# A change to a kernel

A Trainium2 kernel in Tile. Each change is traced through the code before it is run; then its result is given, and at the end why.

## The inputs

From the reference program:

~~~python
kernel_name = 'mk_prb_d1_jaxref_r4_2cd30c'
def setup_inputs(seed: int=0):
    np.random.seed(seed)
    _w = jnp.asarray
    def _L0_attn_setup():
        import jax, jax.numpy as jnp
        import numpy as np
        NUM_HEADS = 16
        HIDDEN = 256
        HEAD_DIM = HIDDEN // NUM_HEADS
        B, L = (1, 512)
        key = jax.random.key(seed)
        ks = jax.random.split(key, 5)
        scale = 1.0 / np.sqrt(HIDDEN)
        x = jax.random.normal(ks[0], (B, L, HIDDEN), dtype=jnp.float32)
        Wq = jax.random.normal(ks[1], (HIDDEN, HIDDEN), dtype=jnp.float32) * scale
        Wk = jax.random.normal(ks[2], (HIDDEN, HIDDEN), dtype=jnp.float32) * scale
        Wv = jax.random.normal(ks[3], (HIDDEN, HIDDEN), dtype=jnp.float32) * scale
        Wo = jax.random.normal(ks[4], (HIDDEN, HIDDEN), dtype=jnp.float32) * scale
        return {'x': x, 'Wq': Wq, 'Wk': Wk, 'Wv': Wv, 'Wo': Wo}
    _L0_attn_in = _L0_attn_setup()
    def _L0_ffn_setup():
        import jax, jax.numpy as jnp
        import numpy as np
        B, S, H, I, E, TOP_K = (1, 512, 256, 512, 8, 2)
        key = jax.random.key(seed)
        ks = jax.random.split(key, 6)
        x = jax.random.normal(ks[0], (B, S, H), dtype=jnp.float32)
        Wr = jax.random.normal(ks[1], (H, E), dtype=jnp.float32) * (1.0 / np.sqrt(H))
        br = jnp.zeros((E,), dtype=jnp.float32)
        W1 = jax.random.normal(ks[2], (E, H, I), dtype=jnp.float32) * (1.0 / np.sqrt(H))
        W3 = jax.random.normal(ks[3], (E, H, I), dtype=jnp.float32) * (1.0 / np.sqrt(H))
        W2 = jax.random.normal(ks[4], (E, I, H), dtype=jnp.float32) * (1.0 / np.sqrt(I))
        return {'x': x, 'Wr': Wr, 'br': br, 'W1': W1, 'W3': W3, 'W2': W2}
    _L0_ffn_in = _L0_ffn_setup()
    _d = {'L0_attn_x': _L0_attn_in['x'], 'L0_attn_Wq': _L0_attn_in['Wq'], 'L0_attn_Wk': _L0_attn_in['Wk'], 'L0_attn_Wv': _L0_attn_in['Wv'], 'L0_attn_Wo': _L0_attn_in['Wo'], 'L0_ffn_Wr': _L0_ffn_in['Wr'], 'L0_ffn_br': _L0_ffn_in['br'], 'L0_ffn_W1': _L0_ffn_in['W1'], 'L0_ffn_W3': _L0_ffn_in['W3'], 'L0_ffn_W2': _L0_ffn_in['W2']}
    _x0 = _d['L0_attn_x']
    _d['L0_attn_x'] = jax.random.normal(jax.random.fold_in(jax.random.key(seed), 1), (8, 1024, 256), dtype=_x0.dtype)
    del _x0
    return _d
~~~

## The kernel

This version passes the check below. Parts that the changes do not touch are left out, as marked.

~~~python
from contextlib import ExitStack
import concourse.bass as bass
import concourse.tile as tile
from concourse import mybir
from concourse._compat import with_exitstack
from concourse.masks import make_identity
F32 = mybir.dt.float32
I32 = mybir.dt.int32
BF16 = mybir.dt.bfloat16
U16 = mybir.dt.uint16
AF = mybir.ActivationFunctionType
ALU = mybir.AluOpType
AX = mybir.AxisListType
P = 128
HEADS = 16
HD = 16
HALF = P // HD
# ... lines 18 to 21 left out
def tile_attention_moe(
    ctx: ExitStack,
    tc: tile.TileContext,
    x: bass.AP,
    wqT: bass.AP,
    wkT: bass.AP,
    wvT: bass.AP,
    woT: bass.AP,
    wr: bass.AP,
    br: bass.AP,
    w1: bass.AP,
    w3: bass.AP,
    w2: bass.AP,
    out: bass.AP,
):
    nc = tc.nc
    B, L, H = x.shape
    E, _, I = w1.shape
    KC = H // P
    IC = I // P
    TB = 512
    NCH = TB // P
    N = B * L
    NBLK = N // TB
    BLK_PER_SEQ = L // TB
    NT = N // P
    NS = 2 * NT
    assert NS == P
    NF = NS + E - 1
    FB = 4
    FT = FB * NCH
    N1 = (2 * FT * P - E * (P - 1) + P - 1) // P
    N2 = NF - N1
    NR = 3
    NM = NF - NR
    assert N2 <= P and N1 <= 32 and 2 * FT * N1 + 32 <= KC * TB
# ... lines 58 to 64 stand in the diff
    dram = ctx.enter_context(tc.tile_pool(name="dram", bufs=1, space=bass.MemoryType.DRAM))
    one = ctx.enter_context(tc.tile_pool(name="one", bufs=1))
    two = ctx.enter_context(tc.tile_pool(name="two", bufs=2))
    three = ctx.enter_context(tc.tile_pool(name="three", bufs=3))
    masked = ctx.enter_context(tc.tile_pool(name="masked", bufs=6))
    ps_mm = ctx.enter_context(tc.tile_pool(name="ps_mm", bufs=4, space=bass.MemoryType.PSUM))
    ps_y = ctx.enter_context(tc.tile_pool(name="ps_y", bufs=2, space=bass.MemoryType.PSUM))
    ps_t = ctx.enter_context(tc.tile_pool(name="ps_t", bufs=2, space=bass.MemoryType.PSUM))
    f_one = ctx.enter_context(tc.tile_pool(name="f_one", bufs=1))
    f_two = ctx.enter_context(tc.tile_pool(name="f_two", bufs=2))
# ... lines 75 to 77 left out
    e_one = early.enter_context(tc.tile_pool(name="e_one", bufs=1))
    e_two = early.enter_context(tc.tile_pool(name="e_two", bufs=2))
    acc_d = dram.tile([FT * P, H], F32, name="acc_d")
    xnT_d = dram.tile([NBLK, P, KC * TB], F32, name="xnT_d")
    tab_d = [
        dram.tile([n, 3], F32, name=f"tab{b}_d") for b, n in enumerate((2 * FT * P, 1 + NS * P))
    ]
    acc_f = acc_d.rearrange("(t c p) h -> t p c h", p=P, c=NCH)
    x_rows = x.flatten_outer_dims()
    out_rows = out.flatten_outer_dims()
    in_order = tc.keep_in_program_order
# ... lines 89 to 98 stand in the diff
    wq_sb = const.tile([P, KC, H], F32, name="wq_sb")
    wkv_sb = const.tile([P, KC, 2, H], F32, name="wkv_sb")
    wo_sb = const.tile([P, KC, H], F32, name="wo_sb")
    wr_sb = const.tile([P, KC, 32], F32, name="wr_sb")
    br_sb = const.tile([P, E], F32, name="br_sb")
    nc.vector.memset(wr_sb, 0.0)
    in_order(nc.sync.dma_start(out=wr_sb[:, :, 0:E], in_=wr.rearrange("(k p) e -> p k e", p=P)))
    in_order(nc.sync.dma_start(out=br_sb, in_=br.partition_broadcast(P)))
    in_order(nc.sync.dma_start(out=wq_sb, in_=wqT.rearrange("(k p) o -> p k o", p=P)))
    for a, w in enumerate((wkT, wvT)):
        in_order(
            nc.sync.dma_start(out=wkv_sb[:, :, a, :], in_=w.rearrange("(k p) o -> p k o", p=P))
        )
    w2_sb = const.tile([P, E * IC * H], F32, name="w2_sb")
    for t in range(FB, FB + 2):
        load_x(t, nc.sync)
    ident = const.tile([P, P], F32, name="ident")
    make_identity(nc, ident)
    causal = const.tile([P, P], F32, name="causal")
    nc.gpsimd.memset(causal, 1.0)
    nc.gpsimd.affine_select(
        out=causal, in_=causal, pattern=[[1, P]], compare_op=ALU.is_ge,
        fill=0.0, base=0, channel_multiplier=-1,
    )
    before = const.tile([P, P], F32, name="before")
    nc.gpsimd.memset(before, 1.0)
    nc.gpsimd.affine_select(
        out=before, in_=before, pattern=[[1, P]], compare_op=ALU.is_ge,
        fill=0.0, base=-1, channel_multiplier=-1,
    )
    ones = const.tile([P, P], F32, name="ones")
    nc.gpsimd.memset(ones, 1.0)
    own = const.tile([P, HALF], F32, name="own")
    nc.gpsimd.memset(own, 1.0)
    nc.gpsimd.affine_select(
        out=own, in_=own, pattern=[[-HD, HALF]], compare_op=ALU.is_ge,
        fill=0.0, base=0, channel_multiplier=1,
    )
    nc.gpsimd.affine_select(
        out=own, in_=own, pattern=[[HD, HALF]], compare_op=ALU.is_ge,
# ... lines 139 to 147 left out
    cols = iota("cols", P, 1, 0, 0)
# ... lines 149 to 151 left out
    tab = f_one.tile([P, NS, 3], F32, name="tab")
    number1 = const.tile([P, 2 * FT], F32, name="number1")
    nc.gpsimd.iota(
        number1, pattern=[[1, 2 * FT]], base=1, channel_multiplier=2 * FT,
        allow_small_or_imprecise_dtypes=True,
    )
    from_end = iota("from_end", NT, 1, -NT, 0)
    count = f_one.tile([P, E, 1], F32, name="count")
# ... lines 160 to 163 left out
    from_last = const.tile([P, FT], F32, name="from_last")
    nc.gpsimd.iota(
        from_last, pattern=[[-1, FT]], base=-1 - FT, channel_multiplier=-2 * FT,
        allow_small_or_imprecise_dtypes=True,
    )
    warm = const.tile([P, 1], F32, name="warm")
# ... lines 170 to 174 left out
    def small_constants():
        nc.vector.tensor_reduce(
            fold, ident.rearrange("p (g r) -> p r g", r=32), op=ALU.add, axis=AX.X
        )
        yield
        nc.vector.tensor_reduce(
            par, own.rearrange("p (r a) -> p a r", a=2), op=ALU.add, axis=AX.X
        )
        yield
        nc.vector.tensor_copy(
            heads.rearrange("p (h d) -> p h d", d=HD),
            own.unsqueeze(2).to_broadcast([P, HALF, HD]),
# ... lines 187 to 200 stand in the diff
    turned = {}
    turned_first = []
    kept = {}
    def first_moments(t):
        less, rstd = (tab[:, t * NCH : (t + 1) * NCH, w] for w in (1, 2))
        st = f_two.tile([P, NCH, 6], F32, tag="st", name="st")
        mv = f_two.tile([P, NCH, 2], F32, tag="mv", name="mv")
        for c in range(NCH + 1):
            if c < NCH:
# ... lines 210 to 216 stand in the diff
        nc.gpsimd.tensor_tensor(rstd, v, neg_half, ALU.pow)
        yield
        nc.vector.scalar_tensor_tensor(less, mv[:, :, 0], -1.0, rstd, ALU.mult, ALU.mult)
        yield
    def moments(t, n):
        def small(name, *shape, dtype=F32):
            return f_two.tile([P, n * NCH, *shape], dtype, tag=name, name=name)
        less, rstd = (tab[:, t * NCH : (t + n) * NCH, w] for w in (1, 2))
        st = small("st", 6)
        mv = small("mv", 2)
        for c in range(n * NCH):
            nc.vector.bn_stats(st[:, c, :], xbs[t + c // NCH][:, c % NCH, :])
            nc.vector.bn_aggr(mv[:, c, :], st[:, c, :])
        v = small("v")
        nc.vector.tensor_scalar(v, mv[:, :, 1], EPS_NORM, None, ALU.add)
        half = small("half")
        nc.vector.tensor_scalar(half, v, -0.5, None, ALU.mult)
        bits = small("bits", dtype=I32)
        nc.vector.tensor_scalar(bits, v.bitcast(I32), 1, None, ALU.arith_shift_right)
        nc.vector.tensor_scalar(bits, bits, -1.0, float(0x5F3759DF), ALU.mult, ALU.add)
        y = bits.bitcast(F32)
        for i in range(4):
            sq = small("sq")
            nc.vector.tensor_tensor(sq, y, y, ALU.mult)
            nc.vector.tensor_tensor(sq, sq, half, ALU.mult)
            y_new = small(f"y{i % 2}") if i < 3 else rstd
            nc.vector.scalar_tensor_tensor(y_new, sq, 1.5, y, ALU.add, ALU.mult)
            y = y_new
        yield
        nc.vector.scalar_tensor_tensor(less, mv[:, :, 0], -1.0, rstd, ALU.mult, ALU.mult)
        yield
    def normalise(t):
        xb = xbs.pop(t)
        less, rstd = (tab[:, t * NCH : (t + 1) * NCH, w] for w in (1, 2))
        for c in range(NCH):
            if t < FB and (c % 2 == 0 or t == FB - 1):
                nc.vector.tensor_scalar(
                    xb[:, c, :], xb[:, c, :], rstd[:, c : c + 1], less[:, c : c + 1],
                    ALU.mult, ALU.add,
                )
            else:
                nc.scalar.activation(
                    xb[:, c, :], xb[:, c, :], AF.Identity, bias=less[:, c : c + 1],
                    scale=rstd[:, c : c + 1],
                )
        scaled[t] = xb
    def turn(t):
# ... lines 264 to 268 left out
        for k in range(KC):
            tp = ps_t.tile([P, TB], F32, tag="t", name="tp")
            for c in range(NCH):
                done = nc.tensor.transpose(
                    tp[:, bass.ts(c, P)], xn[:, c, bass.ts(k, P)], ident
                )
                if t == FB + 1:
                    in_order(done)
            nc.scalar.copy(xnT[:, k, :], tp)
# ... lines 278 to 280 left out
        elif t <= FB:
# ... lines 282 to 284 left out
    def logits(t):
        xnT = turned[t]
        lg_ps = ps_y.tile([P, P], F32, tag="y", name="lg_ps")
        for k in range(KC):
            for c in range(NCH):
                nc.tensor.matmul(
                    lg_ps[32 * c : 32 * c + 32, :], lhsT=wr_sb[:, k, :],
                    rhs=xnT[:, k, bass.ts(c, P)], start=(k == 0), stop=(k == KC - 1),
                    skip_group_check=True,
                )
        return lg_ps
    def add_logits(t, n, tp):
        a = t % ROUND
        if a == 0:
            lgs[t] = f_two.tile([P, ROUND * NCH, E], F32, tag="lg_all", name="lg_all")
        nc.vector.tensor_tensor(
            lgs[t - a][:, a * NCH : (a + n) * NCH, :],
            tp.rearrange("p (c e) -> p c e", e=32)[:, :, 0:E],
            br_sb.unsqueeze(1).to_broadcast([P, n * NCH, E]), ALU.add,
        )
    def logits_turned(t):
        lgT = f_two.tile([P, P], F32, tag="lgT", name="lgT")
        nc.scalar.copy(lgT, logits(t))
        tp = ps_y.tile([P, P], F32, tag="y", name="lg_t")
        nc.tensor.transpose(tp, lgT, ident)
# ... lines 310 to 317 stand in the diff
        n = (b - a) * NCH
        tiles = slice(a * NCH, b * NCH)
        def work(name, *shape):
            return f_three.tile([P, *shape], F32, tag=f"w{len(shape)}", name=name)
        desc_b = desc.unsqueeze(1).to_broadcast([P, n, E])
        lg = lgs.pop(a)
        hits = f_one.tile([P, 2, n, E], F32, tag="hits", name="hits")
        best = []
        for j in range(2):
            best.append(f_two.tile([P, n], F32, tag=f"best{j}", name="best"))
            nc.vector.tensor_reduce(best[j], lg, op=ALU.max, axis=AX.X)
            same = work("same", n, E)
            nc.vector.tensor_tensor(
                same, lg, best[j].unsqueeze(2).to_broadcast([P, n, E]), ALU.is_equal
            )
            nc.vector.tensor_tensor(same, same, desc_b, ALU.mult)
            first = work("first", n)
            nc.vector.tensor_reduce(first, same, op=ALU.max, axis=AX.X)
            nc.vector.tensor_tensor(
                hits[:, j], desc_b, first.unsqueeze(2).to_broadcast([P, n, E]), ALU.is_equal
            )
            if j == 0:
                rest = work("rest", n, E)
                nc.vector.scalar_tensor_tensor(
                    rest.rearrange("p t e -> p (t e)"),
                    hits[:, 0].rearrange("p t e -> p (t e)"), -3.0e38,
                    lg.rearrange("p t e -> p (t e)"), ALU.mult, ALU.add,
                )
                lg = rest
        diff = f_two.tile([P, n], F32, tag="diff", name="diff")
        nc.vector.tensor_tensor(diff, best[1], best[0], ALU.subtract)
        nc.scalar.activation(diff, diff, AF.Exp)
        both = f_one.tile([P, E, n], F32, tag="both", name="both")
# ... lines 351 to 356 stand in the diff
            nc.vector.tensor_copy(reset, new[:, :, 0:n])
        run = f_one.tile([P, E, n], F32, tag="run", name="run")
        nc.vector.tensor_tensor_scan(
            run.rearrange("p e t -> p (e t)"), reset.rearrange("p e t -> p (e t)"),
            both.rearrange("p e t -> p (e t)"), 0.0, ALU.mult, ALU.add,
        )
        cnt_ps = ps_y.tile([P, E * n + E], F32, tag="y", name="cnt_ps")
        for m, what in ((upto_neg, both), (ones, run)):
            counted = nc.tensor.matmul(
                cnt_ps[:, 0 : E * n], lhsT=m, rhs=what.rearrange("p e t -> p (e t)"),
                start=(m is upto_neg), stop=(m is ones),
            )
            if a > 0:
                in_order(counted)
# ... lines 371 to 376 stand in the diff
            pos, cnt_ps[:, 0 : E * n].rearrange("p (e t) -> p e t", e=E),
            count.to_broadcast([P, E, n]), ALU.add,
        )
        nc.vector.tensor_tensor(count[:, :, 0], cnt_ps[:, E * n :], count[:, :, 0], ALU.add)
        mine = f_one.tile([P, 2, n, E], F32, tag="mine4", name="mine")
        nc.vector.tensor_tensor(
            mine, pos.rearrange("p e t -> p t e").unsqueeze(1).to_broadcast([P, 2, n, E]), hits,
            ALU.mult,
# ... lines 385 to 399 stand in the diff
            ALU.add, ALU.mult,
        )
        if a == 0:
            nc.vector.tensor_reduce(free, without, op=ALU.max, axis=AX.X)
        else:
            most = work("most", E)
            nc.vector.tensor_reduce(most, without, op=ALU.max, axis=AX.X)
            nc.vector.tensor_tensor(free, free, most, ALU.max)
        for t in range(a, b):
            del turned[t]
        yield
    def other_tokens(short):
        at_0 = f_one.tile([P, E], F32, name="at_0")
        nc.vector.tensor_scalar(at_0, free, ident[:, 0:1], None, ALU.mult)
        at_0_ps = ps_y.tile([P, E], F32, tag="y", name="at_0_ps")
        in_order(nc.tensor.matmul(at_0_ps, lhsT=ones, rhs=at_0, start=True, stop=True))
        none = f_one.tile([P, E], F32, name="none")
        nc.vector.tensor_scalar(none, free, 0.5, None, ALU.is_lt)
        fill = f_one.tile([P, E], F32, name="fill")
        nc.vector.tensor_tensor(fill, at_0_ps, none, ALU.mult)
        nc.vector.tensor_tensor(fill, fill, free, ALU.add)
        nc.vector.tensor_scalar(fill, fill, -float(P), float(N), ALU.mult, ALU.add)
        nc.vector.tensor_scalar(none, none, row[:, 0:1], None, ALU.mult)
        nc.vector.tensor_tensor(fill, fill, none, ALU.subtract)
        nc.vector.tensor_tensor(fill, fill, short, ALU.mult)
        nc.vector.tensor_scalar(fill, fill, row[:, 0:1], None, ALU.add)
        return fill
    def sizes(up):
        rows_i = f_two.tile([P, E], I32, tag="rows_i", name="rows_i")
        nc.vector.tensor_scalar(rows_i, count[:, :, 0], float(P - 1 if up else 0), None, ALU.add)
        nc.vector.tensor_scalar(rows_i, rows_i, 7, None, ALU.arith_shift_right)
        rows = f_two.tile([P, E], F32, tag="rows", name="rows")
        nc.vector.tensor_tensor(rows, rows_i, base_row, ALU.subtract)
        return rows
    def add_up(rows, name):
        upto = f_one.tile([P, E], F32, name=name)
        nc.vector.tensor_tensor_scan(
            upto, ones[:, 0:1].to_broadcast([P, E]), rows, 0.0, ALU.mult, ALU.add
# ... lines 438 to 465 left out
    def places(n):
        place = f_one.tile([P, 2, n], I32, tag="place", name="place")
        nc.vector.tensor_copy(place, slot[:, :, 0:n])
        in_row = f_one.tile([P, 2, n], I32, tag="in_row", name="in_row")
        nc.vector.tensor_scalar(in_row, place, 7, None, ALU.arith_shift_right)
        nc.vector.tensor_scalar(place, place, P - 1, None, ALU.bitwise_and)
        return in_row, place
    def at_places(place, j, a, at):
        nc.vector.tensor_tensor(
            at, cols.unsqueeze(1).to_broadcast([P, PART, P]),
            place[:, j, a : a + PART].unsqueeze(2).to_broadcast([P, PART, P]), ALU.is_equal,
        )
        return at
    def one_hot(in_row, place, rows, j, a, n):
        at = at_places(
            place, j, a, f_two.tile([P, PART, P], BF16, tag="at_place", name="at_place")
        )
        held = f_two.tile([P, PART, n], BF16, tag="held", name="held")
        nc.vector.tensor_tensor(
            held, rows.unsqueeze(1).to_broadcast([P, PART, n]),
            in_row[:, j, a : a + PART].unsqueeze(2).to_broadcast([P, PART, n]), ALU.is_equal,
        )
        parts = f_two.tile([P, PART, 2, n], BF16, tag="parts", name="parts")
        nc.vector.tensor_scalar(parts[:, :, 0, :], held, row128[:, 0:1], None, ALU.mult)
        for i in range(PART):
            nc.scalar.mul(parts[:, i, 1, :], held[:, i, :], float(1 + j * NT + a + i))
        return at, parts
    def tokens(held, n, tiles, name):
        v = const.tile([P, n], I32, name=f"num{name}")
        nc.vector.tensor_scalar(v, held, -1.0, 0.0, ALU.add, ALU.max)
        src_i = const.tile([P, n], I32, name=f"src{name}")
        nc.vector.tensor_scalar(
            src_i, v, tiles - 1, 7, ALU.bitwise_and, ALU.logical_shift_left
        )
        at = f_one.tile([P, n], I32, tag="at_i", name="at_i")
        nc.vector.tensor_scalar(at, v, tiles.bit_length(), None, ALU.arith_shift_right)
        last_token[0] = nc.vector.tensor_tensor(src_i, src_i, at, ALU.add)
        return v, src_i
    last_token = [None]
    firsts = []
    rows_left = const.tile([1, 1], I32, name="rows_left")
# ... lines 507 to 526 stand in the diff
        _, te_i = numbers_of(past, N1, "1")
        taken = f_one.tile([P, E], F32, name="taken")
        nc.vector.tensor_copy(taken[:, 0:1], upto[:, 0:1])
        nc.vector.tensor_tensor(taken[:, 1:E], upto[:, 1:E], upto[:, 0 : E - 1], ALU.subtract)
        room = f_one.tile([P, E - 1], F32, name="room1")
        nc.vector.tensor_scalar(
            room, taken[:, 0 : E - 1], -1.0, float(ROWS), ALU.mult, ALU.add
        )
# ... lines 535 to 575 stand in the diff
                    skip_group_check=True,
                )
        yield
        sums4 = f_two.tile([P, P], F32, tag="lgT", name="sums4")
        nc.scalar.copy(sums4, sum_ps)
        ps = ps_y.tile([P, N1], F32, tag="y", name="first_ps")
        nc.tensor.matmul(ps, lhsT=sums4, rhs=fold[:, 0:N1], start=True, stop=True)
        num_i, src_i = tokens(ps, N1, FT, "1_i")
        batches[0] = tab_d[0], te_i, num_i, src_i, acc_d, src_i
        firsts.append(taken)
        yield
    def second_batch(taken):
        rows = sizes(True)
        left = f_one.tile([P, E], F32, name="left")
# ... lines 590 to 594 left out
        room = f_one.tile([P, E - 1], F32, name="room2")
        nc.vector.tensor_scalar(
            room, rows[:, 0 : E - 1], -1.0, float(ROWS), ALU.mult, ALU.add
        )
        nc.vector.tensor_tensor(room, room, taken[:, 1:E], ALU.add)
        of_tiles = rows_of(past, past, room, taken[:, 0:1], N2, "rows2")
        in_row, place = places(NT)
        short = f_one.tile([P, E], F32, name="short")
        nc.vector.tensor_scalar(short, rows, 1.5, None, ALU.is_lt)
        num_i = const.tile([P, N2], I32, name="of2_i")
        all_held = f_one.tile([P, N2], F32, name="all_held")
        yield
        for j in range(2):
            for a in range(0, NT, 16):
                ps = ps_y.tile([P, 2, N2], F32, tag="y", name="held_ps")
                for b in range(a, a + 16, PART):
                    at, parts = one_hot(in_row, place, of_tiles, j, b, N2)
                    for i in range(PART):
                        nc.tensor.matmul(
                            ps.rearrange("p w n -> p (w n)"), lhsT=at[:, i, :],
                            rhs=parts[:, i].rearrange("p w n -> p (w n)"),
                            start=(b + i == a), stop=(b + i == a + 15),
                        )
                for w in range(2):
                    if j == 0 and a == 0 and w == 0:
                        nc.vector.tensor_copy(all_held, ps[:, 0, :])
                    else:
                        nc.vector.tensor_tensor(all_held, ps[:, w, :], all_held, ALU.add)
                if j == 0 and a == 16:
                    fill = other_tokens(short)
                    fills = f_one.tile([P, N2], F32, name="fills")
                    for e in range(E):
                        mine = fills
                        if e > 0:
                            mine = f_two.tile([P, N2], F32, tag="mine", name="mine")
                        nc.vector.tensor_scalar(
                            mine, te, float(e), fill[:, e : e + 1], ALU.is_equal, ALU.mult
                        )
                        if e > 0:
                            nc.vector.tensor_tensor(fills, fills, mine, ALU.add)
                yield
        nc.vector.tensor_copy(num_i, all_held)
        _, src_i = tokens(all_held, N2, NT, "2_i")
        empty = f_one.tile([P, N2], F32, tag="at_i", name="empty")
        nc.vector.tensor_scalar(empty, all_held, 0.5, None, ALU.is_lt)
        nc.vector.tensor_tensor(empty, empty, fills, ALU.mult)
        dst_i = const.tile([P, N2], I32, name="dst2_i")
# ... lines 642 to 649 stand in the diff
        nc.vector.scalar_tensor_tensor(dst, z, 0.0, neg, ALU.max, ALU.add)
        yield
    def own_v(va, c, a, b):
        pairs = va[:, c, a:b].rearrange("p g s d -> p g (s d)")
        return pairs.rearrange("p g (q d) -> p g q d", d=HD)[:, :, 0:4:3, :]
    sums = [None]
    blocks = {}
    xnTs = {}
    def fetch(t):
        xnTs[t] = two.tile([P, KC, TB], F32, tag="xnT", name="xnT")
        in_order(
            nc.sync.dma_start(out=xnTs[t].rearrange("p k l -> p (k l)"), in_=xnT_d[t])
        )
    def begin(t):
        names = dict(
            qT=[KC, TB], qm=[KC, 2, TB], kn=[NCH, H], kT=[KC, TB], rden=[NCH, KC, P]
        )
        tiles = {n: one.tile([P, *d], F32, tag=n, name=n) for n, d in names.items()}
        blocks[t] = tiles["qT"], tiles["qm"], tiles["kT"], tiles["kn"], va, tiles["rden"]
    def project_q(t, o):
        qT = blocks[t][0]
        z = ps_mm.tile([P, TB], F32, tag="mm", name="zq")
        for k in range(KC):
            nc.tensor.matmul(
                z, lhsT=wq_sb[:, k, bass.ts(o, P)], rhs=xnTs[t][:, k, :],
                start=(k == 0), stop=(k == KC - 1),
            )
        yield
        yield from elu1(qT[:, o, :], z)
    def mask_q(t, o):
        qT, qm = blocks[t][0:2]
# ... lines 681 to 687 stand in the diff
                    z[:, i, :], lhsT=xnTs[t][:, k, bass.ts(c + i, P)], rhs=wkv_sb[:, k, a, :],
                    start=(k == 0), stop=(k == KC - 1),
                )
        return z
    def project_k(t, c):
# ... lines 693 to 699 stand in the diff
        yield
        for i in range(2):
            nc.scalar.copy(
                own_v(va, c + i, 0, HALF),
                z[:, i, :].rearrange("p (g s d) -> p g s d", d=HD, s=2),
            )
        yield
    def project(t):
        if t > 0:
            begin(t)
            for o in range(KC):
                for _ in project_q(t, o):
                    pass
                mask_q(t, o)
                yield
            for c in range(0, NCH, 2):
                for _ in project_k(t, c):
                    pass
                yield
        else:
            for _ in range(4):
                yield
        qT, qm, kT, kn, va, rden = blocks[t]
        upto_t = two.tile([P, KC], F32, tag="upto_t", name="upto_t")
        fresh = t % BLK_PER_SEQ == 0
        qks = []
        for o in range(KC):
            tp = ps_t.tile([P, TB], F32, tag="t", name="tp")
            for c in range(NCH):
                nc.tensor.transpose(
                    tp[:, bass.ts(c, P)], kn[:, c, bass.ts(o, P)], ident
                )
            nc.scalar.copy(kT[:, o, :], tp)
            ksum = two.tile([P, TB], F32, tag="ksum", name="ksum")
            nc.vector.tensor_tensor_scan(
                ksum, ones[:, 0:1].to_broadcast([P, TB]), kT[:, o, :],
                0.0 if fresh else sums[0][:, o : o + 1], ALU.mult, ALU.add,
            )
            nc.vector.tensor_copy(upto_t[:, o : o + 1], ksum[:, TB - 1 : TB])
            nc.vector.tensor_tensor(ksum, qT[:, o, :], ksum, ALU.mult)
# ... lines 740 to 771 left out
    def scores(t, c):
        qT, qm, kT, kn, va, rden = blocks[t]
        span = bass.ts(c, P)
        s_ps = [ps_mm.tile([P, KC, 2, P], F32, tag="mm", name="s_ps") for r in range(4)]
# ... lines 776 to 782 left out
        s_sb = []
        for r in range(4):
            sm = masked.tile([P, KC * 2, P], F32, tag="s_sb", name="s_sb")
# ... lines 786 to 801 left out
    def weigh(both_ps, t, c, s_sb):
        qT, qm, kT, kn, va, rden = blocks[t]
# ... lines 804 to 828 left out
        if not last:
            new = three.tile([P, KC, P], F32, tag="kv", name="kv")
# ... lines 831 to 843 left out
    def attend(t, c, oT):
        if c == 0:
            ats[t] = one.tile([P, NCH, H], F32, tag="at", name=f"at{t}")
# ... lines 847 to 852 left out
        at = ats[t]
        nc.scalar.copy(at[:, c, :], a_ps)
        to = acc_f if t < FB and not copied else of
        if t == NBLK - 1 and c >= NCH - 2:
            some = slice(0 if c == NCH - 2 else c, c + 1)
# ... lines 858 to 863 left out
    def block_steps(t):
        for i, _ in enumerate(project(t)):
# ... lines 866 to 872 left out
        yield
        done = None
        for c in range(NCH):
# ... lines 876 to 882 left out
            yield
        behind.append(done)
        if t + 1 == NBLK:
            attend(*behind.pop())
            yield
# ... lines 888 to 891 left out
    def attention():
        for t in range(NBLK):
            yield from block_steps(t)
    steps = attention()
    copied = []
    def attend_upto(n, apart=True):
        first = True
        while steps_made[0] < min(n, LAST):
            if apart and not first and steps_made[0] % STEPS not in TOGETHER:
                break
            next(steps)
            steps_made[0] += 1
            first = False
    EN = mybir.EngineType
    with tc.manual_schedule(engines={EN.DVE, EN.Activation, EN.PE, EN.Pool}):
        constants = small_constants()
        next(constants)
        for _ in range(WARMING):
            idle_ps = ps_mm.tile([P, TB], F32, tag="mm", name="idle_ps")
            nc.tensor.matmul(idle_ps[:, 0:P], lhsT=ident, rhs=causal, start=True, stop=True)
        lgT4 = e_one.tile([P, FB, P], F32, name="lgT4")
        lg_ps = {}
# ... lines 914 to 925 stand in the diff
                begin(0)
                next(qs[0])
            elif t == 0:
# ... lines 929 to 992 stand in the diff
        some = slice(a * E // 4, (a + 1) * E // 4)
        in_order(
            nc.sync.dma_start(
                out=w2_sb.rearrange("p (c h) -> p c h", h=H)[
                    :, a * E * IC // 4 : (a + 1) * E * IC // 4, :
                ],
                in_=w2[some].rearrange("e (c p) h -> p (e c) h", p=P),
            )
        )
    for t in range(1, FB + 1):
        in_order(
            nc.sync.dma_start(out=xnT_d[t], in_=kept.pop(t).rearrange("p k l -> p (k l)"))
        )
    def copy_rows(a, b):
        for t in range(a, b):
            rows = slice(t * TB, (t + 1) * TB)
            in_order(nc.sync.dma_start(out=acc_d[rows, :], in_=x_rows[rows, :]))
    copy_rows(0, FB // 2)
    table = nc.sync.dma_start(
        out=tab_d[0].rearrange("(p j i) w -> p j (i w)", j=2, i=FT),
        in_=tab.rearrange("p (j i) w -> p j (i w)", j=2)[:, :, 0 : FT * 3],
    )
    in_order(table)
# ... lines 1016 to 1026 left out
    def of_tile(j):
        return (*batches[0], j) if j < N1 else (*batches[1], j - N1)
    def ffn_load(j):
        table, _, num_i, src_i, _, _, i = of_tile(j)
        xg[j] = ffn4.tile([P, H], F32, tag="xg", name="xg")
# ... lines 1032 to 1076 left out
    def expert_of(j, engine):
        _, te_i, _, _, _, _, i = of_tile(j)
# ... lines 1079 to 1096 left out
    def ffn_hidden(j, last=False):
        gu = []
        for s in range(2):
# ... lines 1100 to 1102 left out
            ps = ps_mm.tile([P, IC, P], F32, tag="mm", name="gu_ps")
            for i in range(IC):
                for k in range(KC):
                    done = nc.tensor.matmul(
                        ps[:, i, :], lhsT=w13[:, k, bass.ts(i, P)], rhs=xgT[j][:, k, :],
                        start=(k == 0), stop=(k == KC - 1),
                    )
                    if last:
                        in_order(done)
            gu.append(ps)
        hT = ffn2.tile([P, IC, P], F32, tag="hT", name="hT")
        silu = nc.scalar.activation(hT, gu[0], AF.Silu)
        if j == 0:
            in_order(silu)
        nc.vector.tensor_tensor(hT, gu[1], hT, ALU.mult)
        hs[j] = hT
    def ffn_out(j, last=False):
        hT = hs.pop(j)
        e = expert_of(j, mybir.EngineType.PE)
        y_ps = ps_y.tile([P, H], F32, tag="y", name="y_ps")
        for i in range(IC):
            done = nc.tensor.matmul(
                y_ps, lhsT=hT[:, i, :], rhs=w2_sb[:, bass.ds(e * (IC * H) + i * H, H)],
                start=(i == 0), stop=(i == IC - 1),
            )
            if last:
                in_order(done)
        ys[j] = ffn5.tile([P, H], F32, tag="y", name="y")
        nc.vector.tensor_scalar(ys[j], y_ps, entry.pop(j)[:, 0:1], None, ALU.mult)
    def ffn_store(j):
        _, _, _, _, rows, dst_i, i = of_tile(j)
        nc.gpsimd.indirect_dma_start(
            out=rows[:, :],
            out_offset=bass.IndirectOffsetOnAxis(ap=dst_i[:, i : i + 1], axis=0),
            in_=ys.pop(j), in_offset=None, compute_op=ALU.add,
        )
    stored = [0]
    def ffn_step(j, behind):
        while loaded[0] < min(NM, j + (5 if j >= READ else 4)):
            ffn_load(loaded[0])
# ... lines 1143 to 1148 stand in the diff
            ffn_turn(j + 1)
        elif j + 1 < NM:
            ffn_join(j + 1)
        if j > 0 and j != NM - 1:
            ffn_out(j - 1)
        for _ in range(2):
            if stored[0] < j - behind:
                ffn_store(stored[0])
                stored[0] += 1
    TURNED = 27
    gathered = ffn_load(0)
    with tc.issue_after(gathered.ins):
        in_order(nc.gpsimd.tensor_copy(te_late, batches[0][1]))
    for j in range(1, 3):
        ffn_load(j)
    loaded = [3]
    ffn_weights(0)
    copy_rows(FB // 2, FB)
# ... lines 1167 to 1178 stand in the diff
    AHEAD = 2 + LISTS // 2 + 3 * (READ - LISTS) // 2
    for j in range(NM + 1):
        if j + 1 < TURNED:
            ffn_norm(j + 1)
        if TURNED <= j + 2 < NM:
            ffn_norm(j + 2)
            ffn_halves(j + 2)
        t = FB + j
        counting = FB < t <= NBLK and t % ROUND == 0
        if counting and t == NBLK:
            for _ in routing:
                pass
        if 0 < j and t < NBLK:
            if j % 2 == 0:
                with tc.issue_after((last_token if j < 4 else last_masked)[0].ins):
                    for _ in moments(t, 2):
# ... lines 1195 to 1197 left out
            if t + 5 < NBLK:
                load_x(t + 5, nc.scalar)
            add_logits(t, 1, logits_turned(t))
            if (t + 1) % ROUND == 0:
                routing = route(t + 1 - ROUND, t + 1)
                next(routing)
        if j == LISTS:
            in_order(
                nc.sync.dma_start(
                    out=tab_d[1][1 : 1 + NS * P, :].rearrange("(p i) w -> p (i w)", p=P),
                    in_=tab.rearrange("p i w -> p (i w)"),
                )
            )
            in_order(nc.sync.dma_start(out=tab_d[1][0:1, :], in_=before[0:1, 0:3]))
            lists = second_batch(taken)
        if LISTS <= j < READ:
            next(lists)
        if LISTS <= j < LISTS + NBLK - FB:
            t = FB + j - LISTS
            rows = slice(t * TB, (t + 1) * TB)
            in_order(nc.sync.dma_start(out=out_rows[rows, :], in_=x_rows[rows, :]))
# ... lines 1219 to 1279 left out
~~~

## The check

Each version is built for the chip and then run in the instruction-level simulator with its race detector on. The run must end, and the outputs must be finite and agree with the reference within bounds. A version can fail by a data race, a semaphore race, a deadlock, NaN or inf, wrong values, a read of memory that it has not written, or a refusal by the build. The simulator fills memory that was never written with NaN and refuses most reads of bytes that still belong to an earlier tile. Tile gives a tile its slot at its first write; tiles of one tag take their slots in the order in which the code first writes them, while other ready work may be reordered; a deadlock over slots is found when the kernel is built. The race detector takes semaphore waits and drains, with what follows from them, as order. Queue order serves between TensorE's matmuls and transposes, except in the row-tile case below; on another engine it does not order a compute instruction's write after an earlier compute instruction's read, whatever the distance. It also counts as data races, when nothing orders them, two engines on one PSUM bank and 32-partition quadrant, reads included; two matmuls from different row tiles of one tiling mode into one bank and quadrant; and two Pool instructions in which different Q7 cores both read or both write the same 16 partitions, the cores being counted from each operand's start partition. A wait on an engine's compute instruction covers its earlier compute instructions. Most reads of SBUF or PSUM bytes last written under another tensor's name are refused, padding included.

## Change 1, to the kernel above

~~~diff
--- before.py
+++ after.py
@@ -58,7 +58,9 @@
     ROWS = N // P
     ROUND = 4
     PART = 4
-    WARMING = 14
+    BY_ACT = 8
+    BY_POOL = 14
+    WARMING = 18
     xf = x.flatten_outer_dims().rearrange("(t c p) h -> t p c h", p=P, c=NCH)
     of = out.flatten_outer_dims().rearrange("(t c p) h -> t p c h", p=P, c=NCH)
     const = ctx.enter_context(tc.tile_pool(name="const", bufs=1))
@@ -89,10 +91,7 @@
     xbs = {}
     for t in range(FB):
         xbs[t] = e_one.tile([P, NCH, H], F32, name=f"xb{t}")
-        step = NCH // 2 if t == 0 else NCH
-        for c in range(0, NCH, step):
-            some = slice(c, c + step)
-            in_order(nc.sync.dma_start(out=xbs[t][:, some, :], in_=xf[t][:, some, :]))
+        in_order(nc.sync.dma_start(out=xbs[t], in_=xf[t]))
     def load_x(t, queue):
         xbs[t] = f_x.tile([P, NCH, H], F32, tag="xb", name=f"xb{t}")
         in_order(queue.dma_start(out=xbs[t], in_=xf[t]))
@@ -187,14 +186,9 @@
         )
         yield
     va = const.tile([P, NCH, HALF, 2, PAIR], F32, name="va")
-    nc.gpsimd.memset(va, 0.0)
     own_of = const.tile([P, KC, PAIR], F32, name="own_of")
-    nc.gpsimd.memset(own_of, 0.0)
     upto_neg = const.tile([P, P], F32, name="upto_neg")
-    nc.gpsimd.tensor_scalar(upto_neg, before, -1.0, None, ALU.add)
     base_row = iota("base_row", E, ROWS, 0, 0)
-    for o in range(KC):
-        nc.gpsimd.tensor_copy(own_of[:, o, o * HALF : (o + 1) * HALF], own)
     causal_b = causal.unsqueeze(1).to_broadcast([P, 4, P])
     lgs = {}
     scaled = {}
@@ -210,7 +204,7 @@
                 nc.vector.bn_stats(st[:, c, :], xbs[t][:, c, :])
             if c > 0:
                 nc.vector.bn_aggr(mv[:, c - 1, :], st[:, c - 1, :])
-            if t == FB and c == 1:
+            if c == NCH - 2:
                 yield
         v = f_two.tile([P, NCH], F32, tag="v", name="v")
         nc.vector.tensor_scalar(v, mv[:, :, 1], EPS_NORM, None, ALU.add)
@@ -310,8 +304,14 @@
         return tp
     MOST = FT
     new = f_one.tile([P, E, MOST], F32, name="new")
-    nc.gpsimd.memset(new, 1.0)
-    nc.gpsimd.memset(new[:, :, 0:1], 0.0)
+    def later_constants():
+        nc.gpsimd.memset(new, 1.0)
+        nc.gpsimd.memset(new[:, :, 0:1], 0.0)
+        nc.gpsimd.tensor_scalar(upto_neg, before, -1.0, None, ALU.add)
+        nc.gpsimd.memset(own_of, 0.0)
+        for o in range(KC):
+            nc.gpsimd.tensor_copy(own_of[:, o, o * HALF : (o + 1) * HALF], own)
+        nc.gpsimd.memset(va, 0.0)
     slot = f_one.tile([P, 2, NT], F32, name="slot")
     free = f_one.tile([P, E], F32, name="free")
     def route(a, b):
@@ -351,6 +351,15 @@
         by_tile = both.rearrange("p e t -> p t e")
         nc.vector.tensor_tensor(by_tile, hits[:, 0], hits[:, 1], ALU.add)
         yield
+        def weights_of():
+            den2 = work("den2", n)
+            nc.vector.tensor_scalar(den2, diff, 1.0, None, ALU.add)
+            wt = tab[:, tiles, 0]
+            nc.vector.reciprocal(wt, den2)
+            second = slice(NT + a * NCH, NT + b * NCH)
+            nc.vector.tensor_tensor(tab[:, second, 0], diff, wt, ALU.mult)
+            if a > 0:
+                nc.vector.tensor_copy(tab[:, second, 1:3], tab[:, tiles, 1:3])
         reset = new[:, :, 0:n]
         if n < MOST:
             reset = f_one.tile([P, E, n], F32, tag="reset", name="reset")
@@ -371,6 +380,8 @@
         nc.tensor.matmul(
             cnt_ps[:, E * n :], lhsT=ones, rhs=run[:, :, n - 1], start=True, stop=True
         )
+        if a == 0:
+            weights_of()
         yield
         pos = f_one.tile([P, E, n], F32, tag="pos", name="pos")
         nc.vector.tensor_tensor(
@@ -385,15 +396,8 @@
         )
         nc.vector.tensor_reduce(slot[:, :, tiles], mine, op=ALU.add, axis=AX.X)
         yield
-        den2 = work("den2", n)
-        nc.vector.tensor_scalar(den2, diff, 1.0, None, ALU.add)
-        wt = tab[:, tiles, 0]
-        nc.vector.reciprocal(wt, den2)
-        second = slice(NT + a * NCH, NT + b * NCH)
-        nc.vector.tensor_tensor(tab[:, second, 0], diff, wt, ALU.mult)
         if a > 0:
-            nc.vector.tensor_copy(tab[:, second, 1:3], tab[:, tiles, 1:3])
-        yield
+            weights_of()
         without = f_one.tile([P, E, n], F32, tag="pos", name="without")
         nc.vector.scalar_tensor_tensor(
             without, both, -1.0, from_end[:, tiles].unsqueeze(1).to_broadcast([P, E, n]),
@@ -507,20 +511,26 @@
     batches = [None, None]
     def first_batch():
         in_row, place = places(FT)
-        late = FT - 2 * PART
         marks = blocks[0][5].rearrange("p c k l -> p (c k l)")
         marked = marks[:, 0 : 2 * FT * N1].rearrange("p (c n) -> p c n", n=N1)
         nc.gpsimd.memset(marks[:, 2 * FT * N1 : 2 * FT * N1 + 32], 0.0)
-        less_place = f_one.tile([P, late], F32, name="less_place")
-        nc.scalar.mul(less_place, place[:, 1, 0:late], -1.0)
-        place_f = f_one.tile([P, 2 * PART], F32, name="place_f")
-        nc.gpsimd.tensor_copy(place_f, place[:, 1, late:FT])
-        late_at = [masked.tile([P, PART, P], F32, tag="s_sb", name="late_at") for _ in range(2)]
-        for i in range(2 * PART):
-            nc.gpsimd.tensor_scalar(
-                late_at[i // PART][:, i % PART, :], cols, place_f[:, i : i + 1],
-                number1[:, FT + late + i : FT + late + i + 1], ALU.is_equal, ALU.mult,
-            )
+        less_place = f_one.tile([P, BY_ACT], F32, name="less_place")
+        nc.scalar.mul(less_place, place[:, 1, 0:BY_ACT], -1.0)
+        place_p = f_one.tile([P, FT], F32, name="place_p")
+        nc.gpsimd.tensor_copy(place_p[:, BY_ACT:FT], place[:, 1, BY_ACT:FT])
+        place_v = f_one.tile([P, FT + FT - BY_POOL], F32, name="place_v")
+        nc.vector.tensor_copy(place_v[:, 0:FT], place[:, 0, 0:FT])
+        nc.vector.tensor_copy(place_v[:, FT:], place[:, 1, BY_POOL:FT])
+        made = [
+            masked.tile([P, PART, P], F32, tag="s_sb", name="made_at")
+            for _ in range(FT // PART)
+        ]
+        def at_one(engine, at, c, place_c):
+            engine.tensor_scalar(
+                at, cols, place_c, number1[:, c : c + 1], ALU.is_equal, ALU.mult
+            )
+        for i in range(BY_ACT, BY_POOL):
+            at_one(nc.gpsimd, made[i // PART][:, i % PART, :], FT + i, place_p[:, i : i + 1])
         upto = add_up(sizes(False), "upto1")
         nc.vector.tensor_scalar(upto, upto, float(N1), None, ALU.min)
         past = past_experts(upto, N1, e_one, "past")
@@ -535,41 +545,38 @@
         jumps = e_one.tile([P, N1, E - 1], F32, name="jumps")
         rows = rows_of(past, jumps, room, None, N1, "rows1")
         yield
-        mid_at = [masked.tile([P, PART, P], F32, tag="s_sb", name="mid_at") for _ in range(2)]
-        for i in range(late):
+        for i in range(BY_ACT):
+            at = made[i // PART][:, i % PART, :]
+            nc.scalar.activation(at, cols, AF.Square, bias=less_place[:, i : i + 1])
             nc.scalar.activation(
-                mid_at[i // PART][:, i % PART, :], cols, AF.Square,
-                bias=less_place[:, i : i + 1],
-            )
-            nc.scalar.activation(
-                mid_at[i // PART][:, i % PART, :], mid_at[i // PART][:, i % PART, :], AF.Relu,
-                bias=number1[:, FT + i : FT + i + 1], scale=from_last[:, i : i + 1],
-            )
+                at, at, AF.Relu, bias=number1[:, FT + i : FT + i + 1],
+                scale=from_last[:, i : i + 1],
+            )
+        yield
         nc.vector.tensor_tensor(
             marked, rows.unsqueeze(1).to_broadcast([P, 2 * FT, N1]),
             in_row.rearrange("p j t -> p (j t)").unsqueeze(2).to_broadcast([P, 2 * FT, N1]),
             ALU.is_equal,
         )
-        nc.vector.tensor_tensor(
-            marked[:, 0:FT], marked[:, 0:FT],
-            number1[:, 0:FT].unsqueeze(2).to_broadcast([P, FT, N1]), ALU.mult,
-        )
-        yield
         sum_ps = ps_y.tile([P, P], F32, tag="y", name="sum_ps")
-        groups = [(late_at, 2), (None, 0), (mid_at, 0), (mid_at, 1), (None, 1), (late_at, 3)]
-        groups += [(None, 2), (None, 3)]
-        for n, (made, g) in enumerate(groups):
-            if made is None:
-                at = at_places(
-                    place, 0, g * PART,
-                    e_two.tile([P, PART, P], F32, tag="at_first", name="at_first"),
-                )
+        groups = [(1, 2), (1, 0), (0, 0), (0, 1), (1, 1), (0, 2), (0, 3), (1, 3)]
+        for n, (j, g) in enumerate(groups):
+            if j == 0:
+                at = e_two.tile([P, PART, P], F32, tag="at_first", name="at_first")
+                for i in range(PART):
+                    c = g * PART + i
+                    at_one(nc.vector, at[:, i, :], c, place_v[:, c : c + 1])
             else:
-                at = made[g % 2]
-            if n == 1:
-                yield
+                at = made[g]
+                for i in range(PART):
+                    c = g * PART + i
+                    if c >= BY_POOL:
+                        at_one(
+                            nc.vector, at[:, i, :], FT + c,
+                            place_v[:, FT + c - BY_POOL : FT + c - BY_POOL + 1],
+                        )
             for i in range(PART):
-                c = N1 * ((0 if made is None else FT) + g * PART + i)
+                c = N1 * (j * FT + g * PART + i)
                 nc.tensor.matmul(
                     sum_ps[32 * i : 32 * i + 32, :], lhsT=marks[:, c : c + 32],
                     rhs=at[:, i, :], start=(n == 0), stop=(n == len(groups) - 1),
@@ -642,8 +649,9 @@
         nc.vector.tensor_tensor(dst_i, src_i, empty, ALU.add)
         batches[1] = tab_d[1], te_i, num_i, src_i, out_rows, dst_i
         yield
-    def elu1(dst, z):
-        neg = two.tile([P, TB], F32, tag="neg", name="neg")
+    def elu1(dst, z, neg=None):
+        if neg is None:
+            neg = two.tile([P, TB], F32, tag="neg", name="neg")
         nc.scalar.activation(neg, z, AF.Relu, scale=-1.0)
         nc.scalar.activation(neg, neg, AF.Exp, scale=-1.0)
         yield
@@ -681,7 +689,10 @@
         for a in range(2):
             nc.scalar.mul(qm[:, o, a, :], qT[:, o, :], par[:, a : a + 1])
     def project_kv(t, c, a):
-        z = ps_mm.tile([P, 2, H], F32, tag="mm", name="zkv"[:2] + "kv"[a])
+        if t == 0 and a == 1:
+            z = ps_t.tile([P, 2, H], F32, tag="t", name="zv")
+        else:
+            z = ps_mm.tile([P, 2, H], F32, tag="mm", name="zkv"[:2] + "kv"[a])
         for i in range(2):
             for k in range(KC):
                 nc.tensor.matmul(
@@ -693,7 +704,8 @@
         kn = blocks[t][3]
         z = project_kv(t, c, 0)
         yield from elu1(
-            kn[:, c : c + 2, :].rearrange("p c h -> p (c h)"), z.rearrange("p c h -> p (c h)")
+            kn[:, c : c + 2, :].rearrange("p c h -> p (c h)"), z.rearrange("p c h -> p (c h)"),
+            blocks[t][2][:, c // 2, :] if t == 0 else None,
         )
     def project_v(t, c):
         z = project_kv(t, c, 1)
@@ -914,12 +926,16 @@
         parts = [first_moments(t) for t in range(FB + 1)]
         qs = [project_q(0, o) for o in range(KC)]
         next(parts[0])
+        next(parts[0])
         for t in range(FB):
             next(parts[t + 1])
             next(parts[t])
             normalise(t)
             if t == 2:
                 nc.scalar.copy(lgT4[:, 0, :], lg_ps.pop(0))
+            elif t == FB - 1:
+                nc.vector.tensor_copy(lgT4[:, 1, :], lg_ps.pop(1))
+            next(parts[t + 1])
             turn(t)
             if t == 1:
                 xnTs[0] = turned_first.pop()
@@ -929,64 +945,63 @@
                 lg_ps[0] = logits(0)
             else:
                 lg_ps[t - 1] = logits(t - 1)
+        later_constants()
+        nc.vector.tensor_copy(lgT4[:, 2, :], lg_ps.pop(2))
+        next(constants)
         next(parts[FB])
         lg4 = ps_t.tile([P, FB * P], F32, tag="t", name="lg4")
-        for t in range(1, FB - 1):
-            nc.vector.tensor_copy(lgT4[:, t, :], lg_ps.pop(t))
-        for t in range(FB - 1):
+        for t in range(2):
             nc.tensor.transpose(lg4[:, bass.ts(t, P)], lgT4[:, t, :], ident)
-        next(constants)
-        next(parts[FB])
         nc.scalar.copy(lgT4[:, FB - 1, :], logits(FB - 1))
-        nc.tensor.transpose(lg4[:, bass.ts(FB - 1, P)], lgT4[:, FB - 1, :], ident)
+        for t in range(2, FB):
+            nc.tensor.transpose(lg4[:, bass.ts(t, P)], lgT4[:, t, :], ident)
         nc.scalar.copy(tab[:, NT : NT + FT, 1:3], tab[:, 0:FT, 1:3])
         add_logits(0, FB, lg4)
         next(qs[1])
         normalise(FB)
         next(qs[0])
         turn(FB)
+        def keep_busy(n, *cols_of):
+            for _ in range(n):
+                idle_ps = ps_mm.tile([P, TB], F32, tag="mm", name="idle_ps")
+                nc.tensor.matmul(idle_ps[:, 0:P], lhsT=ident, rhs=causal, start=True, stop=True)
+        keep_busy(4)
         routing = route(0, FB)
         next(routing)
         next(qs[1])
         next(routing)
-        next(qs[0])
         next(routing)
         listing = first_batch()
+        ks = [project_k(0, c) for c in range(0, NCH, 2)]
+        next(ks[0])
         next(listing)
         next(listing)
+        next(ks[1])
         lg_t = logits(FB)
-        ks = [project_k(0, c) for c in range(0, NCH, 2)]
-        for k in ks:
-            next(k)
-        lgT = f_two.tile([P, P], F32, tag="lgT", name="lgT")
-        nc.scalar.copy(lgT, lg_t)
         vs = [project_v(0, c) for c in range(0, NCH, 2)]
         next(vs[0])
         next(listing)
-        next(routing)
+        next(listing)
+        for q in qs:
+            next(q)
+        next(constants)
+        next(vs[1])
+        lgT = f_two.tile([P, P], F32, tag="lgT", name="lgT")
+        nc.scalar.copy(lgT, lg_t)
+        nc.scalar.activation(warm, ones[:, 0:1], AF.Silu)
+        for k in ks:
+            next(k)
+        mask_q(0, 0)
         next(vs[0])
-        mask_q(0, 0)
-        next(listing)
-        next(qs[1])
-        next(constants)
-        next(listing)
-        nc.scalar.activation(warm, ones[:, 0:1], AF.Silu)
         mask_q(0, 1)
         next(vs[1])
         lg_t = ps_y.tile([P, P], F32, tag="y", name="lg_t")
         nc.tensor.transpose(lg_t, lgT, ident)
-        for k in ks:
-            next(k)
         add_logits(FB, 1, lg_t)
         for _ in moments(FB + 1, 1):
             pass
-        next(vs[1])
-        attend_upto(3, False)
-        for _ in range(3):
-            idle_ps = ps_mm.tile([P, TB], F32, tag="mm", name="idle_ps")
-            nc.tensor.matmul(
-                idle_ps, lhsT=ident, rhs=blocks[0][0][:, 0, :], start=True, stop=True
-            )
+        attend_upto(2, False)
+        keep_busy(14)
         next(routing)
     taken = firsts.pop()
     for a in range(4):
@@ -1143,6 +1158,10 @@
             loaded[0] += 1
         if j + 2 < NM:
             ffn_weights(j + 2)
+        if j < 3:
+            load_x(FB + 3 + j, nc.sync)
+        if j == 0:
+            in_order(nc.sync.dma_start(out=wo_sb, in_=woT.rearrange("(k p) o -> p k o", p=P)))
         if j < NM:
             ffn_hidden(j, j == NM - 1)
         if j + 1 < TURNED:
@@ -1167,12 +1186,7 @@
     ffn_norm(0)
     ffn_turn(0)
     ffn_weights(1)
-    for t in range(FB + 2, FB + 6):
-        load_x(t, nc.sync)
-        if t == FB + 3:
-            in_order(
-                nc.sync.dma_start(out=wo_sb, in_=woT.rearrange("(k p) o -> p k o", p=P))
-            )
+    load_x(FB + 2, nc.sync)
     LATE = 3
     LISTS = NBLK - FB
     READ = LISTS + 10
~~~

### Trace

1. Hunks in diff order.
 - New constants BY_ACT=8 and BY_POOL=14; WARMING becomes 18.
 - `xbs[0]` arrives in one DMA.
 - The Pool set-up of `va`, `own_of`, `upto_neg` and `new` moves into `later_constants()`.
 - `first_moments` yields at c == 2 for every t.
 - `route` gets `weights_of` and loses one yield.
 - `first_batch` is rebuilt: `place_p`, `place_v`, four `made` tiles of tag s_sb, weights in the one-hots instead of in `marked`, and one yield fewer.
 - `elu1` takes an optional `neg`; for block 0 the k path passes a row of kT.
 - The block 0 v projection uses ps_t, tag "t".
 - The manual prologue is reordered, with `keep_busy`.
 - The loads of x tiles 7, 8, 9 and of `wo_sb` move into `ffn_step`.

2. Do the moment generators still line up? Each yields three times: mid, after the pow, after `less`. Part 0 gets two nexts, then trip t=0 gives part 1 its mid, part 0 its `less`, then `normalise(0)`, then part 1 its pow. In trip 3, part 4 gets mid and pow, and the later `next(parts[FB])` writes `less` before `normalise(FB)`. At trip 1, mv of part 2 is written while mv of part 1 is live and mv of part 0 is finished: two live tiles in f_two. Counts and slots agree.

3. Logits in the prologue. `logits(0)` is made at t=0, copied at t=2; `logits(1)` is made at t=2, copied at t=3; `logits(2)` is made at t=3 and copied after the loop; `logits(3)` follows that copy. At most two ps_y tiles are ever needed. `lgT4` rows 0 and 1 are written before the first two transposes, rows 2 and 3 before the last two, and `add_logits(0, FB, lg4)` comes after all four.

4. Moved constants: is anything read earlier than it is written? `new` and `upto_neg` are first read in `route(0, FB)`, traced after `later_constants()`. With n = 16 = MOST, `reset` is `new` itself. `va` is cleared before `project_v` copies into it. The printed reads of `heads` and `par` do not precede their writers either: `small_constants` has three yields and receives three nexts, with par before `mask_q`. All moved Pool instructions start at partition 0, so the same core serves the same 16 partitions in each.

5. `route(0, FB)` now yields after by_tile, after the counts, after slot and at the end: four. The prologue gives three nexts and one last `next(routing)`: four. `weights_of` reads `diff` after its Exp and writes `tab[:, 0:16, 0]` and `tab[:, 64:80, 0]`, well before the `table` DMA. For a > 0 the writes keep their place after slot, and `for _ in routing` drains the last route before the j == LISTS DMA. Any other fixed count of nexts would sit in left-out lines.

6. `first_batch` values. N1 = 3207 // 128 = 25, so marks use 800 + 32 = 832 of 1024. `number1[:, c]` = 1 + 32p + c. ACT makes c = 0..7 of the second choice: `Square` with bias -place, then Relu with scale `from_last` = -number1[FT+i], giving number·(1 - d²) clipped, hence number or 0. Pool makes c = 8..13 from `place_p[:, 8..13]`, written by the tensor_copy of 8:16. DVE makes 14 and 15 from `place_v` columns 16 and 17 of 18, and the first choice from columns 0..15. Is a weight lost with the removed multiply by `number1[:, 0:FT]`? No: `at_one` multiplies by `number1[:, c : c + 1]` for j = 0 and by `FT + c` for j = 1.

7. Groups: (1,2),(1,0),(0,0),(0,1),(1,1),(0,2),(0,3),(1,3) cover all eight once. The last lhsT starts at 25·31 = 775 and ends at 807, inside the zeroed 832. Each i writes its own quadrant of `sum_ps`; start clears bits per bank and quadrant as the Trainium skill's PSUM page states, so n == 0 opens each of four quadrants once. All matmuls use the full 128-row tile. `made[3]` holds two Pool columns and two DVE columns, all written before the (1,3) matmuls.

8. Slots of tag s_sb: four made tiles against bufs=6, with nothing printed before them. The third `at_first` waits for the (0,0) matmuls, which wait only for Pool's `made[2]` and ACT's `made[0]`; neither waits for a later DVE write. Listing yields: rows, ACT loop, matmuls, end; four nexts are given, so `firsts.pop()` finds an entry.

9. ps_mm has four banks. zq0 and zq1 stay live until `for q in qs: next(q)`; the four `keep_busy` tiles pass through the other two, having no reader; zk0 and zk1 then take those two. Would zv be a fifth tile? It would block, but `if t == 0 and a == 1` sends it to ps_t, where two zv tiles fit the two slots after the copies of `turn(FB)`. Each is 512 fp32, one bank. Its i=1 start clears only bits after the i=0 group is finished.

10. ps_y later: `lg_t` holds one slot, `sum_ps` the other; `first_ps` waits for the `sums4` copy, which ACT reaches before the `lgT` copy. `sums4` and `lgT` fit the two slots of tag lgT. No cycle appears.

11. The borrowed kT: `blocks[t][2]` is kT, [P, 2, 512], index c // 2 in {0, 1}. ACT writes it, the DVE step of `elu1` reads it in `for k in ks`, and `project(0)` overwrites it later under the same name; Tile tracks that WAR. q's two neg tiles fill the two "neg" buffers without help from k.

12. Loads. `moments(6, 2)` at j=2 needs tiles 6 and 7: 6 is loaded before the loop, 7 in `ffn_step(0)`. Tiles 8 and 9 come at steps 1 and 2, before j=4. Tile 10 may now take its slot before 9; the depth of f_x and the order inside the loop are left out, but live counts do not grow. `wo_sb` is written in step 0; its reader in `attend` is left out. The `attend_upto(2, False)` before it only enters `project(0)`, which begins with four bare yields.

13. Weighing: the riskiest new access is the kT row used as `neg` with four PSUM banks held at once; the ps_t branch and the order k-next before attention close it. Residual doubt lies in the left-out step counts of attention and the `wo_sb` reader. The forecast is that the version passes.

Verdict before the run: it passes the check (chance of passing: 80 in 100).

### Result

The version passed the check.

## Why change 1 passed

A near version read memory that it had not written, or went out of bounds:

~~~text
RuntimeError: Attempt to read data for sbuf tensor free_174 (id: 43) accessed memory that's uninitialized
~~~

From that version to this one:

~~~diff
--- before.py
+++ after.py
@@ -399,5 +399,4 @@
         if a > 0:
             weights_of()
-        yield
         without = f_one.tile([P, E, n], F32, tag="pos", name="without")
         nc.vector.scalar_tensor_tensor(
~~~

The easiest place to break was the count of `next(routing)` calls. As printed, `route(0, FB)` has four yields: after `by_tile`, the counts, `slot`, and at the end. The prologue gives four nexts: three before `listing = first_batch()`, one after `keep_busy(14)`. The fourth next therefore runs past `slot` and reaches `nc.vector.tensor_reduce(free, without, op=ALU.max, axis=AX.X)`, the first write of `free`.

The near version kept one more `yield`, between `weights_of()` and `without`. The fourth next then stopped there. The loop later rebinds `routing = route(t + 1 - ROUND, t + 1)`, at j = 3 for the first time, and on the printed lines nothing resumes the old generator. So the `a == 0` write of `free` was never issued.

The message names `free_174` as read uninitialised. The reading instruction is not named; likely it is `nc.vector.tensor_tensor(free, free, most, ALU.max)` of the second route, which takes the `else` branch. The deciding rule, in the code, is that a Python generator issues only what its nexts reach; the refusal of the unwritten read is the simulator's. Before change 1 the same route had five yields, and the prologue five nexts. This change removes one of each.

The trace in hindsight. Step 5 decided it: four yields against four nexts, which is the count the near version breaks. It did not name `free` as what hangs on the last next, and step 13 ranked the kT row as the riskiest access instead; the near version's run shows the yield count to be a proven one.

Two false steps. Step 7 puts the last lhsT "inside the zeroed 832": the memset zeroes only columns 800 to 831, and columns 0 to 799 are written through `marked`; columns 775 to 806 are all written, so its conclusion stands. Step 8: the (0,0) matmuls "wait only for Pool's `made[2]` and ACT's `made[0]`"; they also need DVE's `marked` and `at_first` and a `ps_y` slot. Its conclusion stands, since those DVE writes come earlier.

Steps 5 and 12 leaned on left-out lines (other nexts, the depth of f_x, `attend`); the pass settles those doubts for the simulator. The chip is not run.

To carry over. When a change adds or removes a yield in a generator that is stepped by hand and later rebound, count its yields against its nexts and check that the last next reaches the first write of every tile that later code reads.
